# A change to a kernel

A Trainium2 kernel in raw Bass. Each change is traced through the code before it is run; then its result is given, and at the end why.

## The inputs

The reference program's inputs, by name, type and shape:

~~~text
x: float32 [8, 256, 256]
ctx_1024: float32 [8, 120, 256]
mask_1x1xSxS2_ik0: int32 [1, 1, 256, 120]
L0_xattn_w_q: float32 [256, 256]
L0_xattn_w_k: float32 [256, 256]
L0_xattn_w_v: float32 [256, 256]
L0_xattn_w_o: float32 [256, 256]
L0_ffn_gate_w: float32 [256, 64]
L0_ffn_shared_gate_w: float32 [256, 1]
L0_ffn_shared_gate_up_w: float32 [256, 1024]
L0_ffn_shared_down_w: float32 [512, 256]
L0_ffn_expert_gate_up_w: float32 [64, 256, 256]
L0_ffn_expert_down_w: float32 [64, 128, 256]
L1_xattn_W_q: float32 [256, 256]
L1_xattn_b_q: float32 [256]
L1_xattn_W_k: float32 [256, 256]
L1_xattn_b_k: float32 [256]
L1_xattn_W_v: float32 [256, 256]
L1_xattn_b_v: float32 [256]
L1_xattn_W_o: float32 [256, 256]
L1_xattn_b_o: float32 [256]
L1_ffn_gate_weight: float32 [32, 256]
L1_ffn_gate_bias: float32 [32]
L1_ffn_w_gate: float32 [32, 256, 128]
L1_ffn_w_up: float32 [32, 256, 128]
L1_ffn_w_down: float32 [32, 128, 256]
L1_ffn_shared_w_gate: float32 [256, 128]
L1_ffn_shared_w_up: float32 [256, 128]
L1_ffn_shared_w_down: float32 [128, 256]
L1_ffn_anchor_w_gate: float32 [16, 256, 64]
L1_ffn_anchor_w_up: float32 [16, 256, 64]
L1_ffn_anchor_w_down: float32 [16, 64, 256]
~~~

## The kernel

This version passes the check below. Parts that the changes do not touch are left out, as marked.

~~~python
import numpy as np
import concourse.bass as bass
from concourse import mybir
from contextlib import ExitStack
F32 = mybir.dt.float32
I32 = mybir.dt.int32
U32 = mybir.dt.uint32
ALU = mybir.AluOpType
ACT = mybir.ActivationFunctionType
AX = mybir.AxisListType
P = 128
D = 256
NT = 16
NB = 8
SK = 120
H = 16
ROW = 280
E0 = 64
# ... lines 19 to 40 left out
EPS = 1e-5
NTL = T1 + TA
AHEAD, EVERY = 48, 4
NU = 2 * NT
LEAD = 7
NR = 33856
def constants():
    p = np.arange(P, dtype=np.float32)[:, None]
    j = np.arange(P, dtype=np.float32)[None, :]
    t = np.arange(NT, dtype=np.float32)[None, :, None] * P + p[:, :, None]
    k = np.arange(8, dtype=np.float32)[None, None, :]
    parts = [
        ("ident", (p == j)),
        ("upper", (p < j)),
        ("ones", np.ones((P, P))),
        ("d0", (t * Q + 0 * k - OFF).reshape(P, -1)),
        ("d1", (np.where(k < 6, t * Q, t) - OFF).reshape(P, -1)),
        ("spare", (2048 + p) * Q - OFF),
        ("nb0", np.broadcast_to(BIG - CAP * j[:, :E0], (P, E0))),
        ("iota", np.broadcast_to(j[:, :48], (P, 48))),
        ("step", np.broadcast_to(np.where(j == 0, -1, P * j)[:, :16], (P, 16))),
        ("nb1", np.broadcast_to(BIG1 - P * (SEG * j + (j >= R1))[:, :E1], (P, E1))),
# ... lines 63 to 69 stand in the diff
        place[name] = (at, a.shape[1])
        at += a.shape[1]
        cols.append(np.asarray(a, np.float32))
    return np.ascontiguousarray(np.concatenate(cols, 1)), place
def tile_order():
    order, anchors = list(range(AHEAD)), list(range(T1, NTL))
    for i in range(AHEAD, T1):
        order.append(i)
        if (i + 1 - AHEAD) % EVERY == 0:
            order.append(anchors.pop(0))
    return order + anchors
ORDER = tile_order()
ROUTED = ORDER.index(T1 - 1) + 1
FIRST_A = ORDER.index(T1)
def beside(i, late):
    i -= late
    m = i + FRONT if i < 0 else FRONT + i // 3
    if (i >= 0 and i % 3) or not 0 <= m < 12 * (BESIDE - EARLY):
        return None, 0
    g, m = EARLY + m // 12, m % 12
    return (("gate", "up")[m % 2], 4 * g + m // 2) if m < 8 else ("down", 4 * g + m - 8)
class Once:
    def __init__(self, engine, sems):
        self.engine, self.sems, self.had = engine, sems, {}
    def wait_ge(self, name, n):
        if n > self.had.get(name, 0):
            self.engine.wait_ge(self.sems[name], n)
            self.had[name] = n
class Chain:
    def __init__(self, sem):
        self.sem, self.n = sem, 0
    def up(self):
        self.n += 1
        return self.sem, 1
WNAMES = ["wq0", "wk0", "wv0", "wo0", "wq1", "wk1", "wv1", "wo1"]
SIGNALS = (
    ["l_c", "l_ct", "l_mask", "l_wr0", "l_s0", "l_small", "out"]
    + [f"l_x{i}" for i in range(4)] + ["l_" + n for n in WNAMES]
    + [f"sc{i}" for i in range(6)] + ["z_b0", "z_y0", "z_y1", "z_dum"]
    + [f"ew{i}" for i in range(NEW // 2)] + [f"bx{i}" for i in range(NBX)] + [f"yt{i}" for i in range(NYT)]
    + [f"yl{i}" for i in range(3)] + [f"w1_{i}" for i in range(8)] + ["wa"]
    + ["pad_s", "pad_t", "pad_a", "pad_b"] + [f"ya{i}" for i in range(4)]
    + ["p_z", "p_va", "p_set", "p_y", "p_xc"]
    + ["s_kt", "s_tr", "s_q", "s_v", "s_s", "s_t", "s_o", "s_wo", "s_h2t", "s_rt", "s_ps"]
# ... lines 114 to 120 stand in the diff
def build(nc, a, out):
    place = constants()[1]
    ncst = sum(n for _, n in place.values())
    buf0 = nc.dram_tensor("buf0", [E0 * P, ROW], F32)
    buf1 = nc.dram_tensor("buf1", [(DUM_A + 1) * P, ROW], F32)
    yb0 = nc.dram_tensor("yb0", [(2048 + P) * Q, D], F32)
    yb1 = nc.dram_tensor("yb1", [(2048 + P) * Q, D], F32)
    yba = nc.dram_tensor("yba", [2048, D], F32)
    x_d = a["x"].rearrange("b s d -> (b s) d").rearrange("(n p) d -> p n d", p=P)
    out_d = out.rearrange("b s d -> (b s) d").rearrange("(n p) d -> p n d", p=P)
    with ExitStack() as ctx:
        def sb(name, shape, dt=F32):
            return ctx.enter_context(nc.sbuf_tensor(name, shape, dt))
        PS = ctx.enter_context(nc.psum_tensor("PS", [P, 8, 512], F32))
        C = sb("C", [P, ncst])
        def cst(name):
            o, n = place[name]
            return C[:, o:o + n]
        ident, upper, ones = cst("ident"), cst("upper"), cst("ones")
        X = sb("X", [P, NT, D])
        H2T = sb("H2T", [P, 2, NT * P])
        WS1 = sb("WS1", [P, 768])
        BX = sb("BX", [P, 4, ROW])
        XT = sb("XT", [P, 3, 2, P])
        SL = sb("SL", [P, 2, P])
        AC = sb("AC", [P, 3, P])
        AT = sb("AT", [P, 2, P])
        YT = sb("YT", [P, 3, D])
        DF = sb("DF", [P, 4])
        WC = sb("WC", [P, 8])
        DI = sb("DI", [P, NTL], I32)
        TE = sb("TE", [P, NTL])
        TI = sb("TI", [P, NTL], I32)
        JK = sb("JK", [P, 2, 2, 8])
        SS_ = sb("SS_", [P, 2, 512])
        AS_ = sb("AS_", [P, 4, 512])
        BO = sb("BO", [P, D])
        BQK = sb("BQK", [P, 4])
        GB = sb("GB", [P, R1])
        WR1 = sb("WR1", [P, 2, R1])
        SIG = sb("SIG", [P, NT])
        ST = sb("ST", [P, 4, 2, 6])
        MV = sb("MV", [P, 4, 2, 2])
        NW = sb("NW", [P, 4, 2, 2])
        MX = sb("MX", [P, 3, 8])
        BKM = sb("BKM", [P, 4])
        T2_ = sb("T2_", [P, 4, 64])
        KEY = sb("KEY", [P, 4, 64])
        SUM = sb("SUM", [P, 2, 64])
        M8 = sb("M8", [P, 4, 8])
        G8 = sb("G8", [P, 4, 4, 8])
        GS = sb("GS", [P, 4, 16])
        R8 = sb("R8", [P, 4, 2, 8])
        IX = sb("IX", [P, 4, 8], U32)
        AX1 = sb("AX1", [P, 4, 1], U32)
        EW8 = sb("EW8", [P, 4, 8])
        SC1 = sb("SC1", [P, 4, 8])
        RI = sb("RI", [P, 6, 8], I32)
        K8 = sb("K8", [P, 4, 8])
        Z = sb("Z", [P, ROW])
        TU = sb("TU", [P, NTL], I32)
        PAD = sb("PAD", [P, E1], I32)
        TOT = sb("TOT", [P, E1])
        TIL = sb("TIL", [P, E1])
        CUM = sb("CUM", [P, E1])
        CNT = sb("CNT", [P, 8])
        CMP = sb("CMP", [P, E1])
        CNTG = sb("CNTG", [P, 4, 4])
        R = sb("R", [P, NR])
        at = [0]
        def reg(n):
            at[0] += n
            return R[:, at[0] - n:at[0]]
        CT = reg(1920).rearrange("p (c n) -> p c n", c=2)
        for_l0 = at[0]
        CAPM = reg(2 * SK).rearrange("p (n k) -> p n k", n=2)
        MSK = reg(2 * SK).rearrange("p (n k) -> p n k", n=2).bitcast(I32)
        MF = reg(2 * SK).rearrange("p (n k) -> p n k", n=2)
        LG = reg(256).rearrange("p (s e) -> p s e", s=4)
        WR0 = reg(130).rearrange("p (c n) -> p c n", c=2)
        ring = at[0]
        reg(for_l0 + 2048 - ring)
        reg(256)
        KALL = reg(7680).rearrange("p (o c b e k) -> p o c b e k", o=2, c=2, b=NB, e=2)
        AW0R = reg(4 * 512)
        AW0 = AW0R.rearrange("p (w c n) -> p w c n", w=4, c=2)
        YL = [AW0R[:, 0:1024], AW0R[:, 1024:2048], R[:, for_l0:for_l0 + 1024]]
        lo = at[0]
        HH = reg(2 * 512).rearrange("p (s n d) -> p s n d", s=2, n=2)
        HT = reg(2 * 512).rearrange("p (s c t) -> p s c t", s=2, c=2)
        QT = reg(2 * 512).rearrange("p (s c t) -> p s c t", s=2, c=2)
        VAR = reg(NB * 512)
        VA = VAR.rearrange("p (b g e n) -> p b g e n", b=NB, g=8, e=2)
        VAQ = VAR.rearrange("p (b g q d) -> p b g q d", b=NB, g=8, q=4)
        SM = reg(3 * 960).rearrange("p (s h k) -> p s h k", s=3, h=8)
# ... lines 216 to 221 stand in the diff
        SEL = reg(256).rearrange("p (s e) -> p s e", s=4)
        EQ = reg(12 * R1).rearrange("p (s n) -> p s n", s=2)
        T1_ = reg(256).rearrange("p (s e) -> p s e", s=4)
        SG0R = reg(2048)
        SG0 = SG0R.rearrange("p (c n) -> p c n", c=2)
        AW1 = SG0R.rearrange("p (w c n) -> p w c n", w=4, c=2)
        SD0 = reg(1024).rearrange("p (c n) -> p c n", c=4)
        assert at[0] <= NR
        past = lo + 4096
        late = past + 768 * (HELD - 13)
        ring_at = [for_l0 + 2048 + 768 * i if i < 17 else past + 768 * (i - 13) + 3072 * (i >= HELD) for i in range(NEW)]
        EWR = [R[:, o:o + 768] for o in ring_at]
        BXS = [BX[:, i, :] for i in range(4)] + [R[:, NR - ROW * i:NR - ROW * i + ROW] for i in (3, 2, 1)]
        YTS = [YT[:, i, :] for i in range(3)] + [AS_[:, 3, 0:D], AS_[:, 3, D:2 * D], AS_[:, 2, D:2 * D]]
        YTS0 = YTS[0:3] + [R[:, NR - 3 * ROW - D * i:NR - 3 * ROW - D * (i - 1)] for i in (3, 2, 1)]
        SG0L = R[:, late:late + 2048].rearrange("p (c n) -> p c n", c=2)
        SD0L = R[:, late + 2048:late + 3072].rearrange("p (c n) -> p c n", c=4)
        W1 = R[:, 0:24576].rearrange("p (e n) -> p e n", e=R1)
        WA = R[:, 24576:28672].rearrange("p (l n) -> p l n", l=NA)
        WD = R[0:64, 28672:32768].rearrange("p (l n) -> p l n", l=NA)
        YF = R[:, 0:NT * Q * D].rearrange("p (s n) -> p s n", s=NT)
        YA = R[:, 24576:24576 + NT * D].rearrange("p (s n) -> p s n", s=NT)
# ... lines 244 to 253 left out
        S = {name: ctx.enter_context(nc.semaphore(name)) for name in SIGNALS}
# ... lines 255 to 260 left out
        def ps_scores(l, u, half):
            return PS[:, (2 * u + half) % 3 if l else half, :].rearrange("p (h k) -> p h k", k=P)[:, :, 0:SK]
# ... lines 263 to 267 left out
        def mm(e, out_, pairs):
            for i, (left, right) in enumerate(pairs):
                m = e.matmul(out_, left, right, start=(i == 0), stop=(i == len(pairs) - 1))
            return m
        def tr2(e, out_, src):
            e.transpose(out_[:, 0:128], src[:, 0:128], ident)
            return e.transpose(out_[:, 128:256], src[:, 128:256], ident)
# ... lines 275 to 295 left out
        def waits_x(w, l, n):
            if l == 0:
                w.wait_ge(f"l_x{n // 4}", 16)
            elif n in (0, 2):
# ... lines 300 to 302 left out
        def sweep(l, main, prepare, finish, first, behind):
            active = [first] if first is not None else []
            for u in range(4 - LEAD, NU + 1):
                if (u + LEAD) % 4 == 0 and (u + LEAD) // 4 < NB:
                    active.append(prepare((u + LEAD) // 4))
                for slot in range(6):
                    main(u, slot)
                    if slot == 4 and u % 2 and 0 <= u - 2:
                        active.append(finish((u - 2) // 2, active))
                    elif u == NU and slot == 5:
                        active.append(finish(NT - 1, active))
                    step(active)
                    if u >= NU - 5 and (slot % 2 or u == NU):
# ... lines 316 to 321 left out
        def _(e):
            w = Once(e, S)
            def attention(l, behind, ready):
# ... lines 325 to 337 left out
                if l:
# ... lines 339 to 342 left out
                    w.wait_ge("d_ps", 16)
                    w.wait_ge("d_lg", 16)
# ... lines 345 to 349 left out
                def values_out(b):
                    w.wait_ge(f"l_{WNAMES[4 * l + 2]}", 16)
                    m = bank("v", b, sem="d_v", n=8 * l + b + 1)
                    mm(e, m[0:SK, :], [(CT[:, k, b * SK:b * SK + SK], wv[:, k, :]) for k in range(2)]).then_inc(S["s_v"], 1)
                def rows_in(b, i):
                    w.wait_ge("l_c", 16)
                    w.wait_ge("d_h", 16 * l + 2 * b + i + 1)
# ... lines 357 to 373 left out
                def scores(u):
# ... lines 375 to 378 left out
                    if l == 0:
                        w.wait_ge("d_cap", 2 * u)
                    elif u:
                        w.wait_ge("a_ex", 64 + max(1, 2 * u - 1))
# ... lines 383 to 389 left out
                def turn(u, half):
                    z = u % 3
                    w.wait_ge("a_ex", 64 * l + 2 * u + half + 1)
                    if u:
                        if l == 0:
                            w.wait_ge("a_pt", 2 * (u - 1) + half + 1)
                        elif half == 0:
                            w.wait_ge("a_pt", 64 + u)
                        else:
                            w.wait_ge("d_pt", u)
                    for i in range(4):
                        x = e.transpose(PS[0:SK, 3 + half, i * P:i * P + P], SM[:, z, 4 * half + i, :], ident)
                    x.then_inc(S["s_t"], 1)
                def values(u):
                    n = u // 2
                    b = n // 2
                    if l == 0:
                        w.wait_ge("a_pt", 2 * u + 2)
                    else:
                        w.wait_ge("a_pt", 64 + u + 1)
                        w.wait_ge("d_pt", u + 1)
# ... lines 411 to 427 stand in the diff
                    yield from pause(3)
                    pairs = [(CXT[:, k, c, :], wo[:, c, :]) for c in range(2)]
                    w.wait_ge("d_cx", 16 * l + n + 1)
                    w.wait_ge(f"l_{WNAMES[4 * l + 3]}", 16)
                    if l:
                        w.wait_ge("l_small", 128)
                        w.wait_ge("p_set", 4)
                        pairs.append((ones, BO[:, :]))
                    mm(e, bank("wo", n, sem="d_x", n=16 * l + n + 1), pairs).then_inc(S["s_wo"], 1)
                    yield from pause(11)
                    w.wait_ge("d_hr", 16 * l + n + 1)
                    tr2(e, bank("h2t", n, sem="a_h2t", n=16 * l + n + 1), HR[:, n % 6, 0:D]).then_inc(S["s_h2t"], 1)
                    yield from pause(3)
                    w.wait_ge("a_h2t", 16 * l + n + 1)
                    if l == 0:
                        w.wait_ge("l_wr0", 16)
                        m = bank("rt", n, sem="d_lg", n=n + 1)
                        mm(e, m[:, 0:65], [(H2T[:, i, n * P:n * P + P], WR0[:, i, :]) for i in range(2)]).then_inc(S["s_rt"], 1)
                        yield from pause(6)
                    else:
                        w.wait_ge("l_small", 128)
# ... lines 449 to 452 left out
                    w.wait_ge("d_sel", 16 * l + n + 1)
                    if l:
                        w.wait_ge("d_sum", 17 + n)
                    elif n:
# ... lines 457 to 459 left out
                    m = bank("ps", n, sem="d_ps", n=16 * l + n + 1)
# ... lines 461 to 463 left out
                def main(u, slot):
                    v, ahead = u - 1, 0 <= u + 1 < NU
                    if u == NU:
                        if slot == 0:
                            values(u - 2)
                        elif slot == 1:
                            turn(v, 0)
                            turn(v, 1)
                        elif slot == 3:
                            values(v)
                    elif slot == 1 and 0 <= u - 2 < NU:
                        values(u - 2)
                    elif slot == 2 and 0 <= v < NU:
                        turn(v, 0)
                    elif slot == 3:
# ... lines 479 to 497 left out
                def tables():
                    while NT - 1 not in done:
# ... lines 500 to 507 left out
                    for o, col in ((0, 3), (NTL, 2)):
                        e.matmul(m[:, o:o + T1], CNT[:, col:col + 1].broadcast_to([P, P]), ident[:, 0:T1], start=True, stop=True)
                        x = e.matmul(m[:, o + T1:o + NTL], CNT[:, col + 4:col + 5].broadcast_to([P, P]), ident[:, 0:TA],
# ... lines 511 to 513 left out
            def shared(l, nchunk, gate, up, down, ready, groups):
                k = nchunk * groups[0]
                for g in groups:
                    while NT - 1 not in ready:
# ... lines 518 to 520 left out
                    if l == 0:
                        w.wait_ge("l_s0", 32 if g < EARLY else 64)
                        w.wait_ge("d_cap", 64)
                        w.wait_ge("a_pt", 64)
                    else:
                        w.wait_ge("l_small", 128)
                        w.wait_ge("a_ex", 128)
                        w.wait_ge("a_pt", 96)
                        w.wait_ge("d_pt", 32)
                    w.wait_ge("d_cx", 16 * l + 16)
                    z0 = k
                    for i in range(nchunk):
                        ws = k % 2
                        if k == 1:
                            w.wait_ge("d_ps", 16)
                            w.wait_ge("d_lg", 16)
# ... lines 537 to 554 left out
            def turn_rows(i):
# ... lines 556 to 559 left out
                tr2(e, PS[:, j % 2, 0:256], BXS[i % NBX][:, 0:D]).then_inc(S["s_ta"], 1)
            w.wait_ge("d_as", 4 * EARLY)
            w.wait_ge("d_add", 4 * EARLY)
            w.wait_ge("d_lg", 16)
            w.wait_ge("d_ps", 16)
            def shared_step(what, k):
                if what == "down":
# ... lines 567 to 577 left out
                if what == "gate":
# ... lines 579 to 585 left out
            for i in range(-FRONT, E0 + 3):
                if 0 <= i < E0:
                    turn_rows(i)
                what, k = beside(i, 0)
                if what:
                    shared_step(what, k)
# ... lines 592 to 616 left out
            def shared_behind():
                def half(g, weights):
                    w.wait_ge("l_small", 128)
                    w.wait_ge("a_h2t", 16 + 4 * g + 4)
                    w.wait_ge("a_ex", 128)
                    w.wait_ge("a_pt", 96)
                    w.wait_ge("d_pt", 32)
# ... lines 624 to 627 left out
                def downs(g):
                    w.wait_ge("d_cx", 32)
# ... lines 630 to 663 left out
            w.wait_ge("d_cx", 32)
            regs = {}
            for i in range(NTL + 3):
# ... lines 667 to 669 left out
                if 0 <= i - 1 < NTL:
# ... lines 671 to 678 left out
                    src = W1 if ORDER[j] < T1 else WA
                    for k in range(2):
                        x = e.matmul(PS[:, 2 + j % 2, 0:2 * wd], XT[:, j % 3, k, :],
                                     src[:, bass.ds(regs[j], 1), k * 2 * wd:(k + 1) * 2 * wd].rearrange("p a n -> p (a n)"),
                                     start=(k == 0), stop=(k == 1))
                    x.then_inc(S["s_g"], 1)
                if 0 <= i - 2 < NTL:
# ... lines 686 to 689 left out
                    e.transpose(PS[0:wd, 6 + j % 2, 0:P], AC[:, j % 2, 0:wd], ident).then_inc(S["s_t2"], 1)
                if 0 <= i - 3 < NTL:
# ... lines 692 to 695 left out
                    src = W1[:, bass.ds(regs[j], 1), 512:768] if ORDER[j] < T1 else WD[:, bass.ds(regs[j], 1), :]
                    e.matmul(PS[:, 4 + j % 2, 0:256], AT[0:wd, j % 2, :], src.rearrange("p a n -> p (a n)"),
                             start=True, stop=True).then_inc(S["s_y"], 1)
        @block.sync
        def _(e):
            w = Once(e, S)
            def clears():
# ... lines 703 to 705 left out
                for r in range(0, 64, 8):
                    e.dma_start(b0f[:, r:r + 8, :], Z[:, :].unsqueeze(1).broadcast_to([P, 8, ROW])).then_inc(S["z_b0"], 16)
                for k in range(17):
                    w.wait_ge("s_s", 2 * k + 2)
                    rs = slice(4 * k, 4 * k + 4)
                    e.dma_start(y0f[:, rs, :], Z[:, 0:D].unsqueeze(1).broadcast_to([P, 4, D])).then_inc(S["z_y0"], 16)
                    e.dma_start(y1f[:, rs, :], Z[:, 0:D].unsqueeze(1).broadcast_to([P, 4, D])).then_inc(S["z_y1"], 16)
            def w_load(i):
                dst, src, sem = (AW1 if i > 3 else AW0)[:, i % 4, :, :], chunks(WNAMES[i]), S["l_" + WNAMES[i]]
                e.dma_start(dst, src).then_inc(sem, 16)
            def x_load(i):
                e.dma_start(X[:, 4 * i:4 * i + 4, :], x_d[:, 4 * i:4 * i + 4, :]).then_inc(S[f"l_x{i}"], 16)
            e.dma_start(C[:, :], a["cst"]).then_inc(S["l_c"], 16)
# ... lines 719 to 732 left out
            for dst, src in (
                    (BV, a["bv"].partition_broadcast(P)), (BO[0:1, :], a["bo"].unsqueeze(0)), (BQK[:, :], a["bqk"]),
                    (GB[:, :], a["gbias"].partition_broadcast(P)), (WR1[:, :, :], chunks("gate1")),
                    (sg1, chunks("sg1")), (su1, chunks("su1")), (sd1, a["sd1"])):
                e.dma_start(dst, src).then_inc(S["l_small"], 16)
# ... lines 738 to 740 left out
            def e0_load(i):
                s = i % NEW
                if i < NEW:
                    w.wait_ge("s_s", 64)
                    w.wait_ge("s_o", 32)
# ... lines 746 to 754 left out
            def bx0_load(i):
                if i >= NBX:
                    w.wait_ge("s_ta", i - NBX + 1)
                    w.wait_ge("d_wc", i - NBX + 1)
                elif i >= 4:
                    w.wait_ge("s_dn", 4 * EARLY)
                e.dma_start(BXS[i % NBX], buf0[i * P:i * P + P, :]).then_inc(S[f"bx{i % NBX}"], 16)
            for i in range(NT - 6, NT):
# ... lines 763 to 777 left out
            def yl_loads():
# ... lines 779 to 781 left out
                for n in range(NT):
                    if n + 3 < NT:
# ... lines 784 to 787 left out
                waits_x(w, 1, NT - 1)
# ... lines 789 to 794 left out
            w.wait_ge("s_o", 32 + 12)
# ... lines 796 to 798 left out
            w.wait_ge("s_o", 64)
# ... lines 800 to 808 left out
            def bx1_load(i):
                w.wait_ge("d_tab", 1)
                r = e.value_load(TU[0:1, ORDER[i]:ORDER[i] + 1], min_val=0, max_val=DUM_A)
                if i == 0:
                    for n in range(NT - 6, NT):
# ... lines 814 to 817 left out
                elif i == 4:
                    w.wait_ge("pad_t", 16 * 4)
                elif i == 8:
                    w.wait_ge("pad_a", 16 * 8)
                elif i == 16:
                    w.wait_ge("pad_b", 16 * 16)
                elif i == FIRST_A:
                    w.wait_ge("pad_s", 16 * 12)
                    w.wait_ge("pad_a", 16 * 16)
                w.wait_ge("s_ta", E0 + max(0, i - NBX + 1))
# ... lines 828 to 851 left out
        def _(e):
# ... lines 853 to 873 left out
            def main(u, slot):
                at_now[:] = [u, slot]
            def keep_pace(l):
                u, slot = at_now
                if 0 <= u < NU:
                    if l == 0:
                        w.wait_ge(("d_cap", "d_cap", "d_mx", "d_mx", "a_ex", "a_ex")[slot], 2 * u + (1, 2, 1, 2, 2, 2)[slot])
                    else:
                        w.wait_ge(("d_mx", "a_ex", "d_mx", "a_ex", "a_ex", "a_ex")[slot], 64 + 2 * u + (1, 1, 2, 2, 2, 2)[slot])
# ... lines 883 to 897 left out
            def add_back(i, yb, same):
                w.wait_ge("a_yt", i + 1)
                w.wait_ge("d_di", i + 1)
                if same is not None:
                    slot, n = result(same)
                    w.wait_ge(f"yt{slot}", 16 * n)
# ... lines 904 to 911 left out
            def y_add():
                for n in range(NT):
# ... lines 914 to 936 left out
        def _(e):
            w = Once(e, S)
            own = Chain(S["a_own"])
# ... lines 940 to 943 left out
            def attention(l, behind, ready):
                def rstd(s, m, sem):
                    ve, rs = NW[:, s, 0, 0:m], NW[:, s, 1, 0:m]
                    e.activation(ve, ve, ACT.Ln).then_inc(*own.up())
                    w.wait_ge("a_own", own.n)
                    e.activation(rs, ve, ACT.Exp, scale=-0.5).then_inc(S[sem], 1)
                def keys_in(half, odd):
                    w.wait_ge("s_kt", 4 * l + half + 1)
                    src = PS[:, key_bank(l, 0, half), 0:480].rearrange("p (b k) -> p b k", b=4)
                    for side in range(2 * odd, 2 * odd + 2):
                        dst = KALL[:, odd, 0, 4 * half:4 * half + 4, side % 2, :]
                        if l == 0:
                            w.wait_ge("l_c", 16)
                            e.activation(dst, src, ACT.Copy, scale=cst("side")[:, side:side + 1]).then_inc(S["a_kt"], 1)
                        else:
                            w.wait_ge("d_bq", 2)
                            e.activation(dst, src, ACT.Identity, bias=BKM[:, side:side + 1],
                                         scale=cst("side")[:, side:side + 1]).then_inc(S["a_kt"], 1)
                def spread(b):
                    w.wait_ge("d_ln", 8 * l + b + 1)
                    rstd(b % 2, 2, "a_ln")
                def rows_in(b, i):
# ... lines 966 to 968 left out
                    e.copy(HT[:, b % 2, :, i * P:i * P + P], two(misc(l, "ht", 2 * b + i))).then_inc(S["a_ht"], 1)
                def queries_in(b, c):
# ... lines 971 to 973 left out
                    if l == 0:
                        e.activation(QT[:, b % 2, c, :], misc(l, "q", b, c), ACT.Copy, scale=0.25).then_inc(S["a_q"], 1)
                    else:
                        w.wait_ge("d_bq", 2)
                        e.activation(QT[:, b % 2, c, :], misc(l, "q", b, c), ACT.Identity, bias=BQK[:, c:c + 1],
                                     scale=0.25).then_inc(S["a_q"], 1)
# ... lines 980 to 986 left out
                if l:
                    keys_in(1, 1)
                for c in range(2):
                    queries_in(0, c)
                if l == 0:
                    keys_in(0, 1)
                    keys_in(1, 1)
                def prepare(b):
                    yield from pause(6)
                    spread(b)
                    yield from pause(7)
                    for i in range(2):
                        rows_in(b, i)
                        yield from pause(4)
                    yield from pause(4)
                    for c in range(2):
                        queries_in(b, c)
                        yield from pause(4)
                def exps(u, half):
                    z = u % 3
                    src = SM[:, z, 4 * half:4 * half + 4, :] if l == 0 else ps_scores(l, u, half)
# ... lines 1008 to 1016 stand in the diff
                    w.wait_ge("s_t", 64 * l + 2 * u + half + 1)
                    if u > 1:
                        w.wait_ge("s_o", 32 * l + u - 1)
                    e.copy(PT[0:SK, r, :, :], PS[0:SK, 3 + half, :].rearrange("p (h t) -> p h t", h=4)).then_inc(S["a_pt"], 1)
                def rest(n):
                    s = n % 2
# ... lines 1023 to 1031 stand in the diff
                    w.wait_ge("d_ln2", 16 * l + n + 1)
                    rstd(2 + n % 2, 1, "a_ln2")
                    yield from pause(7)
                    w.wait_ge("s_h2t", 16 * l + n + 1)
                    if l:
                        w.wait_ge("s_gu", 16)
                    e.copy(H2T[:, :, n * P:n * P + P], two(misc(l, "h2t", n))).then_inc(S["a_h2t"], 1)
                    yield
                    scattered(w, l, n - 6)
                    e.copy(hr[:, 264:272], cst("d1" if l else "d0")[:, 8 * n:8 * n + 8]).then_inc(S["a_d"], 1)
                    if l == 0:
                        yield from pause(4)
                        w.wait_ge("d_lg", n + 1)
                        e.activation(SIG[:, n:n + 1], SIG[:, n:n + 1], ACT.Exp, scale=-1.0).then_inc(S["a_sig"], 1)
                        yield from pause(2)
                        w.wait_ge("d_sn", n + 1)
                        e.activation(EW8[:, s, :], M8[:, s, :], ACT.Exp, bias=SC1[:, s, 0:1],
                                     accum_out=SC1[:, s, 1:2]).then_inc(S["a_ew"], 1)
                    else:
                        yield from pause(2)
                        w.wait_ge("s_rt", 16 + n + 1)
                        e.activation(T1_[:, s, 0:R1], misc(l, "rt", n)[:, 0:R1], ACT.Exp, scale=-1.0).then_inc(S["a_sco"], 1)
                    ready.add(n)
                def main(u, slot):
                    here, v = 0 <= u < NU, u - 1
                    if u == NU:
                        if slot == 2:
# ... lines 1059 to 1061 left out
                        elif slot == 4:
                            rest(NT - 1)
                        return
                    if slot == 1 and here and l:
                        exps(u, 0)
                    elif slot == 2 and here and l == 0:
                        exps(u, 0)
                    elif slot == 3:
                        if 0 <= v < NU:
                            turned(v, 0)
                        if here and l:
                            exps(u, 1)
                    elif slot == 4:
                        if 0 <= v < NU and l == 0:
                            turned(v, 1)
                        if here and l == 0:
                            exps(u, 1)
                    if slot == 2 and u % 2 and 0 <= u - 2 < NU:
# ... lines 1080 to 1085 left out
            def shared(l, nchunk, ready, groups):
                k = nchunk * groups[0]
                for g in groups:
                    while NT - 1 not in ready:
# ... lines 1090 to 1102 left out
            def yt_out(i):
# ... lines 1104 to 1106 left out
                slot, n = result(i)
                if n > 1:
                    w.wait_ge(f"yt{slot}", 16 * (n - 1))
                if slot > 2:
                    w.wait_ge("s_dn", 4 * EARLY if i < E0 else 32)
                e.activation((YTS0 if i < E0 else YTS)[slot], PS[:, 4 + j % 2, 0:256], ACT.Copy, scale=WC[:, j % 8:j % 8 + 1]).then_inc(
                    S["a_yt"], 1)
            for i in range(-FRONT, E0 + 3):
# ... lines 1115 to 1120 left out
                what, k = beside(i, 1)
                if what == "up":
# ... lines 1123 to 1161 left out
            for i in range(NTL + 3):
# ... lines 1163 to 1172 left out
                if 0 <= i - 2 < NTL:
# ... lines 1174 to 1177 left out
                    e.copy(AT[0:wd, j % 2, :], PS[0:wd, 6 + j % 2, 0:P]).then_inc(S["a_at"], 1)
# ... lines 1179 to 1185 left out
        def _(e):
# ... lines 1187 to 1189 left out
            def attention(l, route, rows, behind, ready):
                def values_in(b):
                    m = misc(l, "v", b)[0:SK, :].rearrange("p (g e d) -> p g e d", g=8, e=2)
                    w.wait_ge("s_v", 8 * l + b + 1)
                    if l == 0:
                        w.wait_ge("p_va", 1)
                        e.tensor_copy(VAQ[0:SK, b, :, 0:4:3, :], m).then_inc(S["d_v"], 1)
                    else:
                        w.wait_ge("s_o", 32)
                        e.tensor_tensor(VAQ[0:SK, b, :, 0:4:3, :], m, BV[0:SK, :].rearrange("p (g e d) -> p g e d", g=8, e=2),
                                        ALU.add).then_inc(S["d_v"], 1)
# ... lines 1201 to 1208 left out
                def keys_in():
                    for odd, half in ((0, 0), (0, 1), (1, 0), (1, 1)):
                        w.wait_ge("s_kt", 4 * l + half + 3)
                        src = PS[:, key_bank(l, 1, half), 0:480].rearrange("p (b k) -> p b k", b=4)
                        for side in range(2 * odd, 2 * odd + 2):
                            dst, keep = KALL[:, odd, 1, 4 * half:4 * half + 4, side % 2, :], cst("side")[:, side:side + 1]
                            if l == 0:
                                e.tensor_scalar(dst, src, keep, None, ALU.mult).then_inc(S["d_kt"], 1)
                            else:
                                e.tensor_scalar(dst, src, BQK[:, 3:4], keep, ALU.add, ALU.mult).then_inc(S["d_kt"], 1)
                def stats(ns, s):
                    for i, n in enumerate(ns):
                        if s < 2:
                            waits_x(w, l, n)
                        else:
                            w.wait_ge("d_x", 16 * l + n + 1)
# ... lines 1225 to 1233 left out
                    e.tensor_scalar(NW[:, s, 0, 0:len(ns)], MV[:, s, 0:len(ns), 1], EPS, None, ALU.add).then_inc(
                        S["d_ln" if s < 2 else "d_ln2"], 1)
                    yield from pause(3)
                def prepare(b):
                    s = b % 2
                    yield from stats([2 * b, 2 * b + 1], s)
                    for i in range(2):
# ... lines 1241 to 1245 left out
                        e.tensor_scalar(HH[:, s, i, :], X[:, 2 * b + i, :], MV[:, s, i, 0:1], NW[:, s, 1, i:i + 1],
                                        ALU.subtract, ALU.mult).then_inc(S["d_h"], 1)
# ... lines 1248 to 1258 left out
                def cap(u, half):
                    n, z = u // 2, u % 3
                    w.wait_ge("s_s", 2 * u + half + 1)
                    if u > 2:
                        w.wait_ge("s_t", 2 * (u - 3) + half + 1)
                    e.scalar_tensor_tensor(
                        out=SM[:, z, 4 * half:4 * half + 4, :], in0=ps_scores(l, u, half), scalar=-1.0e9,
                        in1=CAPM[:, n % 2, :].unsqueeze(1).broadcast_to([P, 4, SK]),
                        op0=ALU.max, op1=ALU.min).then_inc(S["d_cap"], 1)
                def highest(u, half):
                    z, hs = u % 3, slice(4 * half, 4 * half + 4)
                    if l == 0:
                        w.wait_ge("d_cap", 2 * u + half + 1)
                    else:
                        w.wait_ge("s_s", 64 + 2 * u + half + 1)
                    if u > 2:
                        w.wait_ge("a_ex", 64 * l + 2 * (u - 3) + half + 1)
                    e.tensor_reduce(MX[:, z, hs], ps_scores(l, u, half) if l else SM[:, z, hs, :], AX.X, ALU.max,
                                    negate=True).then_inc(S["d_mx"], 1)
                def turned(u):
                    w.wait_ge("s_t", 64 + 2 * u + 2)
                    if u > 1:
# ... lines 1281 to 1286 stand in the diff
                    w.wait_ge("s_o", 32 * l + 2 * n + 2)
                    if n > 1:
                        w.wait_ge("s_wo", 16 * l + n - 1)
                    e.tensor_tensor(CXT[:, s, :, :], two(PS[:, 6, 0:256]), two(RCT[:, s, :]), ALU.mult).then_inc(S["d_cx"], 1)
                def finish(n, active):
                    gs = 2 + n % 2
                    yield from pause(5)
                    w.wait_ge("s_wo", 16 * l + n + 1)
                    e.tensor_tensor(X[:, n, :], misc(l, "wo", n), X[:, n, :], ALU.add).then_inc(S["d_x"], 1)
                    yield
                    yield from stats([n], gs)
                    w.wait_ge("a_ln2", 16 * l + n + 1)
                    scattered(w, l, n - 6)
                    e.tensor_scalar(HR[:, n % 6, 0:D], X[:, n, :], MV[:, gs, 0, 0:1], NW[:, gs, 1, 0:1],
                                    ALU.subtract, ALU.mult).then_inc(S["d_hr"], 1)
                    yield from pause(8)
                    yield from route(n)
                    yield from pause(1 if l else 0)
                    yield from rows(n)
                    ready.add(n)
# ... lines 1307 to 1313 stand in the diff
                        return
                    if slot == 0 and here:
                        cap(u, 0) if l == 0 else highest(u, 0)
                    elif slot == 1 and here and l == 0:
                        cap(u, 1)
                    elif slot == 2 and here:
# ... lines 1320 to 1326 stand in the diff
                            divide((u - 3) // 2)
                sweep(l, main, prepare, finish, None, behind)
            def shared(l, nchunk, ready, add, groups):
                k = nchunk * groups[0]
                for g in groups:
                    while NT - 1 not in ready:
                        yield
                    for i in range(nchunk):
                        ws, z = k % 2, k % 4
                        yield from pause(3)
                        w.wait_ge("a_ss", (0, 16)[l] + k + 1)
                        w.wait_ge("s_gu", (0, 16)[l] + k + 1)
                        if nchunk * (g - (2 if nchunk == 1 else 0)) + i >= 4 or l:
                            w.wait_ge("s_dn", max(0, 16 * l + (4 * g if nchunk == 4 else 4 * (g - 3))))
                        e.tensor_tensor(AS_[:, z, :], SS_[:, ws, :], PS[:, 2 * ws + 1, :], ALU.mult).then_inc(S["d_as"], 1)
                        k += 1
                        yield from pause(3)
                    for j in range(4):
                        n = 4 * g + j
                        yield from pause(3)
                        w.wait_ge("s_dn", 16 * l + n + 1)
                        add(n, (4, 6)[j % 2])
            def route0(n):
# ... lines 1350 to 1355 left out
                e.tensor_copy(SIG[:, n:n + 1], m[:, 64:65]).then_inc(S["d_lg"], 1)
# ... lines 1357 to 1364 left out
                e.tensor_scalar(SC1[:, s, 0:1], M8[:, s, 0:1], -1.0, None, ALU.mult).then_inc(S["d_sn"], 1)
# ... lines 1366 to 1369 left out
                e.tensor_tensor(SEL[:, s, :], RP[:, s, :], LG[:, s, :], ALU.not_equal).then_inc(S["d_sel"], 1)
# ... lines 1371 to 1377 left out
                e.reciprocal(SC1[:, s, 2:3], SC1[:, s, 1:2]).then_inc(*dv.up())
                t = dv.n
                w.wait_ge("dv", t1)
                e.reciprocal(SIG[:, n:n + 1], SIG[:, n:n + 1]).then_inc(*dv.up())
# ... lines 1382 to 1384 left out
            def rows0(n):
# ... lines 1386 to 1390 left out
                e.tensor_tensor(T2_[:, s, :], cst("nb0"), PO, ALU.subtract).then_inc(S["d_ps"], 1)
                if n:
                    w.wait_ge("d_sum", n)
                w.wait_ge("d_sel", n + 1)
                e.tensor_tensor(SUM[:, 1 - k, :], SUM[:, k, :], SEL[:, s, :], ALU.add).then_inc(S["d_sum"], 1)
                yield
                w.wait_ge("d_ps", n + 1)
# ... lines 1398 to 1414 left out
            e.tensor_scalar(BKM[:, :], cst("side"), BQK[:, 2:3], None, ALU.mult).then_inc(S["d_bq"], 1)
# ... lines 1416 to 1419 left out
            def matches(i, scalar, part):
                j = i if i < E0 else i - E0
                ids, dd, ww = (BXS[i % NBX][:, o:o + 8] for o in (256, 264, 272))
                e.scalar_tensor_tensor(out=JK[:, j % 2, 0, :], in0=ids, scalar=scalar, in1=dd, op0=ALU.is_equal, op1=ALU.mult,
                                       accum_out=DF[:, j % 4:j % 4 + 1]).then_inc(*dv.up())
# ... lines 1425 to 1427 left out
                e.scalar_tensor_tensor(out=JK[:, j % 2, 1, :], in0=ids, scalar=scalar, in1=ww, op0=ALU.is_equal, op1=ALU.mult,
                                       accum_out=WC[:, j % 8:j % 8 + 1]).then_inc(S["d_wc"], 1)
# ... lines 1430 to 1432 left out
                else:
                    e.tensor_scalar(DI[:, j:j + 1], DF[:, j % 4:j % 4 + 1], cst("spare"), OFF + part,
                                    ALU.min, ALU.add).then_inc(S["d_di"], 1)
            def xt_copy(i):
                j = i if i < E0 else i - E0
                w.wait_ge("s_ta", i + 1)
# ... lines 1439 to 1444 left out
            for i in range(-FRONT, E0 + 3):
# ... lines 1446 to 1455 left out
                what, k = beside(i, 1)
                if what == "up":
# ... lines 1458 to 1461 left out
                elif what == "down":
# ... lines 1463 to 1480 left out
            def route1(n):
# ... lines 1482 to 1486 left out
                e.tensor_copy(mk[:, R1:40], cst("pad")[:, 0:8]).then_inc(*dv.up())
# ... lines 1488 to 1493 left out
                e.reciprocal(sco, sco).then_inc(*dv.up())
# ... lines 1495 to 1524 left out
                e.scalar_tensor_tensor(
                    out=mk[:, 0:R1].rearrange("p (g k) -> p g k", g=4),
                    in0=CNTG[:, s, :].unsqueeze(2).broadcast_to([P, 4, 8]), scalar=-1.0e30,
# ... lines 1528 to 1555 left out
                e.tensor_tensor(eq, idf[:, 0:6].unsqueeze(2).broadcast_to([P, 6, R1]),
                                cst("iota")[:, 0:R1].unsqueeze(1).broadcast_to([P, 6, R1]), ALU.is_equal).then_inc(*dv.up())
# ... lines 1558 to 1560 left out
                e.tensor_scalar(SEL[:, s, R1:E1], cst("iota")[:, 0:NA], SC1[:, s, 4:5], None, ALU.is_equal).then_inc(
                    S["d_sel"], 1)
                w.wait_ge("dv", t)
                w.wait_ge("d_sel", 16 + n + 1)
# ... lines 1565 to 1567 left out
                e.tensor_tensor(eq, eq, sco.unsqueeze(1).broadcast_to([P, 6, R1]), ALU.mult).then_inc(*dv.up())
# ... lines 1569 to 1585 left out
                e.reciprocal(SC1[:, s, 2:3], SC1[:, s, 1:2]).then_inc(*dv.up())
# ... lines 1587 to 1589 left out
            def totals():
# ... lines 1591 to 1594 left out
                e.tensor_tensor(PADF[:, :], TOT[:, :], cst("nb1"), ALU.subtract).then_inc(*dv.up())
                w.wait_ge("dv", dv.n)
                e.tensor_scalar(PAD[:, :], PADF[:, :], BIG1, None, ALU.add).then_inc(S["d_pad"], 1)
            def rows1(n):
                if n == NT - 1:
# ... lines 1600 to 1603 left out
                e.tensor_tensor(T2_[:, s, 0:E1], cst("nb1"), PO, ALU.subtract).then_inc(S["d_ps"], 1)
                yield
                w.wait_ge("d_ps", 16 + n + 1)
# ... lines 1607 to 1643 left out
            def tables():
                while NT - 1 not in pos_done:
                    yield
                e.tensor_tensor(CM3, TOT[:, :].unsqueeze(2).broadcast_to([P, E1, 16]),
                                cst("step").unsqueeze(1).broadcast_to([P, E1, 16]), ALU.is_gt).then_inc(*dv.up())
# ... lines 1649 to 1660 left out
                part = cst("part")
                for i, (es, top, lowest, dummy) in enumerate(two_):
                    c = CNT[:, 4 * i:4 * i + 4]
                    e.tensor_scalar(CMP[:, es], CUM[:, es], part, 0.0, ALU.is_le, ALU.add, accum_out=c[:, 0:1]).then_inc(*dv.up())
                    e.scalar_tensor_tensor(out=PADF[:, es], in0=CUM[:, es], scalar=part, in1=TIL[:, es], op0=ALU.is_le,
                                           op1=ALU.mult, accum_out=c[:, 1:2]).then_inc(*dv.up())
# ... lines 1667 to 1723 left out
def by_partition(gate, up, down=None):
    n = gate.shape[0]
    both = np.stack([gate.reshape(n, 2, P, -1), up.reshape(n, 2, P, -1)], 3)
    a = both.transpose(2, 0, 1, 3, 4).reshape(P, n, -1)
    return a if down is None else np.concatenate([a, down.transpose(1, 0, 2)], 2)
def by_strips(wo):
    return np.concatenate([wo[:P], wo[P:].reshape(4, 32, -1)[[1, 0, 3, 2]].reshape(P, -1)], 0)
def kernel(**inputs):
    import concourse.bacc as _bacc
    from concourse.bass_utils import run_bass_kernel_spmd as _run
    g = {k: np.asarray(v) for k, v in inputs.items()}
    c = np.ascontiguousarray
    arrays = {
        "x": g["x"],
        "cst": constants()[0],
        "ctxT": c(g["ctx_1024"].reshape(NB * SK, D).T),
        "mask": c(g["mask_1x1xSxS2_ik0"].reshape(256, SK)),
# ... lines 1741 to 1744 left out
        "bqk": np.concatenate([g["L1_xattn_b_q"].reshape(2, P).T, g["L1_xattn_b_k"].reshape(2, P).T], 1),
        "bv": g["L1_xattn_b_v"], "bo": g["L1_xattn_b_o"],
        "gate0": np.concatenate([g["L0_ffn_gate_w"], g["L0_ffn_shared_gate_w"]], 1),
        "sgu0": g["L0_ffn_shared_gate_up_w"], "sd0": g["L0_ffn_shared_down_w"],
        "ew": np.concatenate([g["L0_ffn_expert_gate_up_w"].reshape(E0, 2, P, D).transpose(0, 2, 1, 3).reshape(E0, P, 2 * D),
# ... lines 1750 to 1758 left out
    for name, v in arrays.items():
        v = np.ascontiguousarray(v)
# ... lines 1761 to 1766 left out
~~~

## The check

Each version is built for the chip and then run in the instruction-level simulator with its race detector on. The run must end, and the outputs must be finite and agree with the reference within bounds. A version can fail by a data race, a semaphore race, a deadlock, NaN or inf, wrong values, a read of memory that it has not written, or a refusal by the build. The simulator fills memory that was never written with NaN and refuses most reads of bytes that still belong to an earlier tile.

## Change 1, to the kernel above

~~~diff
--- before.py
+++ after.py
@@ -63,7 +63,6 @@
         ("part", p),
         ("pad", np.full((P, 8), NEG)),
         ("side", np.concatenate([(p // 32 % 2 == i) & (p % 32 // 16 == j) for i in range(2) for j in range(2)], 1)),
-        ("pair", np.broadcast_to((j[:, :64] < 16) | (j[:, :64] >= 48), (P, 64))),
     ]
     at, place, cols = 0, {}, []
     for name, a in parts:
@@ -114,7 +113,7 @@
     + ["s_gu", "s_dn", "s_ta", "s_g", "s_t2", "s_y", "s_tot", "s_tab"]
     + ["a_own", "a_kt", "a_ln", "a_ht", "a_q", "a_ex", "a_pt", "a_rc", "a_ln2", "a_h2t", "a_d", "a_sig", "a_ew", "a_sco"]
     + ["a_ss", "a_sl", "a_at", "a_yt"]
-    + ["dv", "d_ln", "d_h", "d_v", "d_cap", "d_mx", "d_pt", "d_cx", "d_x", "d_ln2", "d_hr", "d_lg", "d_sn", "d_sel", "d_ps"]
+    + ["dv", "d_ln", "d_h", "d_v", "d_cap", "d_mx", "d_pt", "d_rc", "d_cx", "d_x", "d_ln2", "d_hr", "d_lg", "d_sn", "d_sel", "d_ps"]
     + ["d_sum", "d_ri", "d_as", "d_add", "d_xt", "d_wc", "d_di", "d_ac", "d_kt", "d_bq", "d_xc", "d_tot", "d_pad", "d_cnt"]
     + ["d_tab", "d_xf", "d_out"]
 )
@@ -216,6 +215,8 @@
         PT = reg(4 * 512).rearrange("p (s h t) -> p s h t", s=4, h=4)
         CXT = reg(2 * 256).rearrange("p (s c t) -> p s c t", s=2, c=2)
         RCT = reg(2 * 256).rearrange("p (s n) -> p s n", s=2)
+        DEN = reg(4 * 16).rearrange("p (s h) -> p s h", s=4)
+        RDT = reg(2 * 256).rearrange("p (s n) -> p s n", s=2)
         HR = reg(6 * ROW).rearrange("p (s n) -> p s n", s=6)
         BV = reg(D)
         RP = reg(256).rearrange("p (s e) -> p s e", s=4)
@@ -411,17 +412,17 @@
                     w.wait_ge("d_v", 8 * l + b + 1)
                     if n:
                         w.wait_ge("d_cx", 16 * l + n)
-                    for what in range(2):
-                        for side in range(2):
-                            for half in range(2):
-                                r = 2 * half + u % 2
-                                for c in range(2):
-                                    q = r ^ c
-                                    left = VA[0:SK, b, 4 * c + r, side, :] if what == 0 else \
-                                        cst("pair")[0:SK, 32 * side:32 * side + 32]
-                                    x = e.matmul(PS[32 * q:32 * q + 32, 6, 256 * what + P * c:256 * what + P * c + P], left,
-                                                 PT[0:SK, 2 * (u % 2) + half, 2 * c + side, :],
-                                                 start=(side == 0), stop=(side == 1))
+                    for side in range(2):
+                        for half in range(2):
+                            r = 2 * half + u % 2
+                            for c in range(2):
+                                q = r ^ c
+                                x = e.matmul(PS[32 * q:32 * q + 32, 6, P * c:P * c + P], VA[0:SK, b, 4 * c + r, side, :],
+                                             PT[0:SK, 2 * (u % 2) + half, 2 * c + side, :], start=(side == 0), stop=(side == 1))
+                    if u % 2:
+                        w.wait_ge("d_rc", 16 * l + n + 1)
+                        for c in range(2):
+                            x = e.transpose(PS[:, 6, 256 + P * c:256 + P * c + P], RDT[:, n % 2, P * c:P * c + P], ident)
                     x.then_inc(S["s_o"], 1)
                 def finish(n, active):
                     s, k = n % 4, n % 2
@@ -1008,9 +1009,14 @@
                     w.wait_ge("d_mx", 64 * l + 2 * u + half + 1)
                     if l and u > 2:
                         w.wait_ge("s_t", 64 + 2 * (u - 3) + half + 1)
+                    n = u // 2
+                    if l or n > 3:
+                        w.wait_ge("d_rc", 16 * l + n - 3)
                     for i in range(4):
                         h = 4 * half + i
-                        x = e.activation(SM[:, z, h, :], src[:, i, :], ACT.Exp, bias=MX[:, z, h:h + 1])
+                        g = 8 * (i // 2) + 2 * ((2 * half + u % 2) ^ (i // 2)) + i % 2
+                        x = e.activation(SM[:, z, h, :], src[:, i, :], ACT.Exp, bias=MX[:, z, h:h + 1],
+                                         accum_out=DEN[:, n % 4, g:g + 1])
                     x.then_inc(S["a_ex"], 1)
                 def turned(u, half):
                     r = 2 * (u % 2) + half
@@ -1023,9 +1029,7 @@
                     w.wait_ge("s_o", 32 * l + 2 * n + 2)
                     if n > 1:
                         w.wait_ge("d_cx", 16 * l + n - 1)
-                    e.activation(RCT[:, s, :], PS[:, 6, 256:512], ACT.Ln).then_inc(*own.up())
-                    w.wait_ge("a_own", own.n)
-                    e.activation(RCT[:, s, :], RCT[:, s, :], ACT.Exp, scale=-1.0).then_inc(S["a_rc"], 1)
+                    e.copy(RCT[:, s, :], PS[:, 6, 256:512]).then_inc(S["a_rc"], 1)
                 def finish(n, active):
                     s, hr = n % 4, HR[:, n % 6, :]
                     yield from pause(9)
@@ -1281,6 +1285,12 @@
                         w.wait_ge("s_o", 32 + u - 1)
                     e.tensor_copy(PT[0:SK, 2 * (u % 2) + 1, :, :], PS[0:SK, 4, :].rearrange("p (h t) -> p h t", h=4)).then_inc(
                         S["d_pt"], 1)
+                def invert(n):
+                    w.wait_ge("a_ex", 64 * l + 4 * n + 4)
+                    if l or n > 1:
+                        w.wait_ge("s_o", 32 * l + 2 * n - 2)
+                    e.reciprocal(RDT[:, n % 2, :].rearrange("p (h d) -> p h d", h=16),
+                                 DEN[:, n % 4, :].unsqueeze(2).broadcast_to([P, 16, 16])).then_inc(S["d_rc"], 1)
                 def divide(n):
                     s = n % 2
                     w.wait_ge("a_rc", 16 * l + n + 1)
@@ -1307,7 +1317,9 @@
                 def main(u, slot):
                     here, v = 0 <= u < NU, u - 1
                     if u == NU:
-                        if slot == 2 and l:
+                        if slot == 0:
+                            invert(NT - 1)
+                        elif slot == 2 and l:
                             turned(v)
                         elif slot == 5:
                             divide(NT - 1)
@@ -1320,7 +1332,9 @@
                         highest(u, 0 if l == 0 else 1)
                     elif slot == 3 and here and l == 0:
                         highest(u, 1)
-                    elif slot == 4:
+                    if slot == 2 and here and u and u % 2 == 0:
+                        invert(u // 2 - 1)
+                    if slot == 4:
                         if 0 <= v < NU and l:
                             turned(v)
                         if 0 <= u - 2 < NU and u % 2:
~~~

### Trace

1. Hunks in order.
- `constants`: drops `"pair"`, 64 columns of `C`.
- `SIGNALS`: adds `d_rc`.
- `R`: inserts `DEN` (64 floats) and `RDT` (512) after `RCT`. Everything from `HR` to `SD0` moves up 576 floats, while views fixed to `NR` or to constants stay.
- PE `values`: drops the `pair` matmuls. Odd `u` waits for `d_rc`, then transposes `RDT` into PSUM bank 6, columns 256:512.
- ACT `exps`: waits for `d_rc`, accumulates into `DEN`.
- ACT `rest`: Ln/Exp becomes one copy.
- DVE: new `invert`, called at slot 2 of even `u` and at `NU` slot 0. `elif slot == 4` becomes `if slot == 4`.

2. Is anything still using `pair`? The printed uses were only in `values`. The other constants are addressed by name through `place`, and `pair` stood last in `parts`, so none of them shifts. The omitted lines cannot be checked for the name.

3. Do the `DEN` columns match the partitions? The new index is `g = 8c + 2q + side`, with i=2c+side and q=r^c.
- u=0: half 0 has r=0, giving g=0,1 and 10,11. Half 1 has r=2, giving 4,5 and 14,15.
- u=1: r=1 gives 2,3 and 8,9. r=3 gives 6,7 and 12,13.
All 16 columns are written before use. `RDT` column 16g+d is 128c+32q+16·side+d, and the transpose puts it on the right partition at 256+128c. The sum runs over 120 keys, as before. The layout closes.

4. Is `DEN` read too early or overwritten too early? `invert(n)` waits `a_ex` 64l+4n+4, which is the last half of u=2n+1. n=0 needs 4, n=7 needs 32, n=15 needs 64. Reuse of slot n%4 waits `d_rc` 16l+n-3: n=4 needs 1, and layer 1 with n=0 needs 13, after `invert(12)`. ACT is a strict FIFO, with the increment on its fourth activation. Closed by those waits.

5. Is `RDT` safe? `invert(n)` reuses n%2 after `s_o` 2n-2. For n=2 that is 2, after the transposes of n=0. Layer 1 with n=0 needs 30, after n=14; n=1 needs 32. The reading side waits `d_rc` 16l+n+1. Both directions close.

6. Can the new waits cycle? `invert(0)` is issued at u=2 slot 2, `values(1)` at u=3 slot 1. `invert(14)` is issued at u=30 and `values(29)` at u=31. `invert(15)` is at `NU` slot 0 and `values(31)` at `NU` slot 3. `invert(n)` needs only exps of u=2n+1, whose maxima DVE issued earlier, and older values. No cycle appears. The `if slot == 4` edit leaves slots 0 to 3 as they were.

7. Do the bank 6 transposes spoil a group? Each `u` has one group per quadrant: u=0 uses q=0,1,2,3 and u=1 uses 1,0,3,2. All groups are closed before the transposes. The Trainium skill's PSUM page says `first_mm` clears bits and leaves data, so columns 0:256 survive. Matmuls complete in order, so `s_o` on the last transpose covers all. ACT copies after `s_o` 2n+2, DVE reads after `a_rc`, and the next n's writes wait `d_cx`. Closed.

8. Are the operands legal? The reciprocal reads a stride-0 SBUF view and writes fp32 SBUF. The transpose is fp32, SBUF to PSUM. `accum_out` takes a [P,1] view, as `SC1` does. Nothing offends.

9. Does `R` still fit? `W1` fixes R1 at 24576/768 = 32. Running totals: `CT` 1920, `KALL` ends 11904, `lo` 13952, `QT` ends 17024, `VAR` 21120, `SM` 24000, `PT` 26048, `CXT` 26560, `RCT` 27072, `DEN` 27136, `RDT` 27648, `HR` 29328, `BV` 29584, `RP` 29840, `SEL` 30096, `EQ` 30480, `T1_` 30736, `SG0R` 32784, `SD0` 33808. The assert against 33856 holds with 48 spare. `R` does not grow in SBUF.

10. Which views at fixed addresses does the shift run into? `BXS` 4 to 6 take `NR-840:NR`, 33016 to 33856, now mostly over `SD0` (32784 to 33808). `bx0_load` waits `s_dn` 4*EARLY, after the early down products, and later groups have the `SD0L` copy. That closes.
`YTS0` 3 to 5 take 32248:32504, 32504:32760 and 32760:33016. Before, `SG0R` was 30160:32208 and ended 40 floats short of them. Now it is 30736:32784. As `SG0` it is guarded in `yt_out` by `w.wait_ge("s_dn", 4 * EARLY ...)`.

11. `SG0R` is also `AW1`, the layer 1 attention weights: `dst = (AW1 if i > 3 else AW0)[:, i % 4, :, :]`. Each weight is 512 floats, so `wv1` is 31760:32272 and `wo1` 32272:32784. `YTS0` slot 3 overlaps the last 24 floats of `wv1` and 232 of `wo1`, slot 4 lies wholly in `wo1`, and slot 5 overlaps its last 24. What orders these? `yt_out` waits on its slot's own DMA and on `s_dn` 4*EARLY, never on an `l_w…1` semaphore. PE's wait on the weight covers only the load, not ACT's writes of `YTS0`.

12. When is `AW1` loaded? The calls to `w_load(4..7)` are in omitted lines. They must come after the early shared work frees `SG0`. The ring `EWR` starts at 3968 and covers 17 slots to 17024, over `AW0` (11904:13952), and `YL` takes `AW0` too. `AW1` lies apart from both, which suits a load during layer 0's experts. Such a load writes `wo1` while ACT writes `YTS0` and the output DMAs read it. If the load instead waited for the last expert results, the overlap would be harmless. The printed lines do not settle this.

13. Other shifted regions: `WA` 24576:28672 now covers `DEN` and `RDT`, whose last users end by `s_o` 64. `WD` 28672:32768 covers `HR`'s tail through `SG0R`. The waits for those loads are omitted.

14. Weighing: the arithmetic, new semaphores and PSUM use hold. The certain change that no printed wait covers is the overlap of `AW1` with `YTS0` slots 3 to 5, which the old offsets avoided by 40 floats. With the weights prefetched during the layer 0 experts, ACT's scaled outputs and the weight DMA touch the same bytes unordered, reported as a data race before wrong values could be compared. The forecast is a data race, with real doubt over the omitted load time.

Verdict before the run: it fails with a data race (chance of passing: 40 in 100).

### Result

The version failed with a data race.

~~~text
RaceCondition: Single-core race (core 0)
WRITE(R) without proper synchronization with prior op WRITE(R) that updates l_wv1 to 16, but this WRITE only waited on l_wv1 >= 0. The prior op is SDMA packets on HWDGE queue of SP (qSPDynamicHW) engines 0,1,2,3,4,5,6,7,8,9,10,11,12,13,14,15 (#97 on engine 0).
Prior Instruction I-9665 :  SP DMACopy out=[dt.float32@R_set+31760:[[33856, 128], [256, 2], [1, 256]]] in=[dt.float32@in_wv1_set:[[256, 128], [32768, 2], [1, 256]]] queue=qSPDynamicHW mode=Copy oob_is_err=True cce_op=AluOpType.bypass single_packet=False ant_dge_precooked=True  update:S[l_wv1]+=16
Current Instruction I-16097 : ACT Activation wait:S[s_dn]>=4 out=[dt.float32@R_set+32248:[[33856, 128], [1, 256]]] in=[dt.float32@PS_set+2560:[[4096, 128], [1, 256]], 0, dt.float32@WC_set+3:[[8, 128], [1, 1]], 0] func=ActivationFunctionType.Copy  update:S[a_yt]++1
~~~

## Trying a fix

Step 11 found it: the load updating `l_wv1` fills 31760:32272, and the `a_yt` activation, waiting only `s_dn`>=4, writes 32248:32504. The repair must restore `AW1`'s old address; moving `DEN` and `RDT` behind `SD0` restores all shifted views, under `bx0_load`'s and `bx1_load`'s waits.

~~~diff
--- before.py
+++ after.py
@@ -216,6 +216,4 @@
         CXT = reg(2 * 256).rearrange("p (s c t) -> p s c t", s=2, c=2)
         RCT = reg(2 * 256).rearrange("p (s n) -> p s n", s=2)
-        DEN = reg(4 * 16).rearrange("p (s h) -> p s h", s=4)
-        RDT = reg(2 * 256).rearrange("p (s n) -> p s n", s=2)
         HR = reg(6 * ROW).rearrange("p (s n) -> p s n", s=6)
         BV = reg(D)
@@ -228,4 +226,6 @@
         AW1 = SG0R.rearrange("p (w c n) -> p w c n", w=4, c=2)
         SD0 = reg(1024).rearrange("p (c n) -> p c n", c=4)
+        DEN = reg(4 * 16).rearrange("p (s h) -> p s h", s=4)
+        RDT = reg(2 * 256).rearrange("p (s n) -> p s n", s=2)
         assert at[0] <= NR
         past = lo + 4096
~~~

`AW1` returns to 30160:32208, below `YTS0` at 32248. `DEN` and `RDT` take 33232:33808, clear of `YTS0` and `WD`; the total stays 33808 of 33856. They share bytes only with `BXS` slots 4 to 6, whose loads wait for `s_dn` 4*EARLY in layer 0 and `d_tab` in layer 1, after the last `RDT` reads. The remaining risk is a left-out fixed view at the tail, or a layer 1 fault that the stop hid. A pass is likely. Chance of passing: 88 in 100.

The patched version passed the check.

The pass confirms that the restored offsets remove the reported race and that the check finds no other fault in the patched version; the patched version was not run on a chip. The claim that `DEN` and `RDT` share bytes only with `BXS` slots 4 to 6 rests partly on left-out lines, since `HELD` and `NEW`, which place the views of `ring_at`, `SG0L` and `SD0L`, are not printed. The try also names no wait that orders the layer 0 uses of those `BXS` slots before the layer 1 writes of `DEN` and `RDT`; for that order the text has only the pass. It cures the fault, adds no wait and keeps the whole change, leaving 48 floats of `R` spare. "The repair must restore `AW1`'s old address" is too strong: another placement clear of `YTS0` and of the other views in use then, or loading `AW1` only after the last use of `YTS0`, would also do.

## Why change 1 failed

The deciding rule comes from the message and the code: unordered writes to shared bytes need a wait. The DMA skill page says only the full completion count means that the data has landed. Before the change distance alone protected these lines: `AW1` ended 40 floats below `YTS0`.

On a chip, ACT landing last damages `wv1`, and the DMA landing last damages an expert result. Harm is likely, not run.

The trace in hindsight. Step 11 decided it. Its claim that `yt_out` never waits on a layer 1 weight semaphore rested partly on left-out lines; the message confirms it for `l_wv1`. Step 12 left open when the weights are loaded, as those calls are not printed; the message settles that the `wv1` load is not ordered with the activation. The overlap with `wo1` was not reported; in the patched version it is gone as well. Step 2 is borne out: a left-out `cst("pair")` would have stopped the build, and this version was built and run. Step 12 counts only the first 17 slots of `ring_at`; any further slots start at 21120 or above, and how far they reach depends on `HELD` and `NEW`, so its statement that `AW1` lies apart from the ring is not shown by the printed lines. Steps 10 and 13 also lean on left-out lines. The pass does not test their shifted layout, since the patch puts the views they discuss back at their old offsets and moves `DEN` and `RDT` to the tail, above `WD`.

To carry over. When a buffer is inserted into a region carved by a running offset, recompute every later view and its aliases against all views whose addresses do not move with it, not just the total against the size. For each new overlap, find the waits that order the two users, or move one of them clear.
